# A change to a kernel

A Trainium2 kernel in raw Bass. Each change is traced through the code before it is run; then its result is given, and at the end why.

## The inputs

From the reference program:

~~~python
kernel_name = 'mk_conv_preact_d4_conv_nchw2048_r4_1588b6'
~~~

The reference program's inputs, by name, type and shape:

~~~text
x: float32 [4, 512, 16, 32]
L0_conv_gate_w: float32 [8, 512]
L0_conv_w1: float32 [8, 1024, 512]
L0_conv_w2: float32 [8, 512, 1024]
L0_conv_w3: float32 [8, 1024, 512]
L1_conv_w3: float32 [512, 1, 3]
L1_conv_w7: float32 [512, 1, 7]
L1_conv_w15: float32 [512, 1, 15]
L1_conv_w_mix: float32 [32, 96]
L2_conv_w3: float32 [512, 1, 3]
L2_conv_w7: float32 [512, 1, 7]
L2_conv_w15: float32 [512, 1, 15]
L2_conv_w_mix: float32 [32, 96]
L3_conv_w3: float32 [512, 1, 3]
L3_conv_w7: float32 [512, 1, 7]
L3_conv_w15: float32 [512, 1, 15]
L3_conv_w_mix: float32 [32, 96]
~~~

## The kernel

This version passes the check below. Parts that the changes do not touch are left out, as marked.

~~~python
import concourse.bass as bass
from concourse import mybir
from contextlib import ExitStack
P = 128
BATCH, SEQ, D, F, E = 4, 512, 512, 1024, 8
QUARTERS = SEQ // P
TILES = BATCH * QUARTERS
TOKENS = BATCH * SEQ
TOP_K = 2
KD = D // P
KF = F // P
GROUP = SEQ // 32
GROUP_LANES = GROUP // QUARTERS
EPS = 1e-5
MAX_BLOCKS = (TOP_K * TOKENS + E * (P - 1)) // P
STRIDE = 2
META = 4
ROW = D + META
LOW = -3.0e38
FREE = 1
LAYERS, HEADS, HD = 3, 16, 32
SCALES = (3, 7, 15)
HEAD_IN = len(SCALES) * HD
PHASES = QUARTERS
PAIR = 2
PT = PAIR * QUARTERS
LEAD = 4
CHUNK_STARTS = [0, 128, 256, 64, 192, 448, 384, 320]
CHUNKS = len(CHUNK_STARTS)
XW = D + 64
def head_place(h):
    start = HEAD_IN * h % D
    begin = start // P * P if start % P <= P - HEAD_IN else (start - 64) // P * P + 64
    return CHUNK_STARTS.index(begin), start - begin
def head_taps(h):
    return SCALES[min((HEAD_IN * h + HEAD_IN - 1) // D, 2)]
CHUNK_HEADS = [[h for h in range(HEADS) if head_place(h)[0] == c] for c in range(CHUNKS)]
ORDER = [h for hs in CHUNK_HEADS for h in hs]
# ... lines 39 to 42 left out
MIX_COLS = _at
TAPS = max(SCALES)
MIX_MAX = TAPS * HD
EARLY = 6
def build(nc, x, gate_wT, w13T, w2T, taps, mixT, out):
    f32, f32r, i32, u32 = mybir.dt.float32, mybir.dt.float32r, mybir.dt.int32, mybir.dt.uint32
    ALU, ACT, AX = mybir.AluOpType, mybir.ActivationFunctionType, mybir.AxisListType
    slots_x = nc.dram_tensor("slots_x", [(MAX_BLOCKS + 1 + E) * P, ROW], f32).ap()
    acc = nc.dram_tensor("acc", [TOKENS + P, D], f32).ap()
    with ExitStack() as ctx:
        def sb(name, shape):
            return ctx.enter_context(nc.sbuf_tensor(name, shape, f32))
        ident = sb("ident", [P, P])
        group_mean = sb("group_mean", [P, P])
        taps_sb = sb("taps_sb", [P, LAYERS + 1, HEADS, TAPS])
        mix_sb = sb("mix_sb", [P, LAYERS + 1, 2, HD])
        taps_in = ctx.enter_context(nc.semaphore("taps_in"))
        experts_part(nc, x, gate_wT, w13T, w2T, slots_x, acc, ident, group_mean, taps, mixT, taps_sb, mix_sb, taps_in)
        conv_part(nc, acc, out, ident, group_mean, taps_sb, mix_sb, taps_in)
def wait_apart(eng, semaphore, value, counter):
    eng.wait_ge(semaphore, value)
    eng.sem_inc(counter, 1)
def experts_part(nc, x, gate_wT, w13T, w2T, slots_x, acc, ident, group_mean, taps, mixT, taps_sb, mix_sb, taps_in):
    f32, f32r, i32, u32 = mybir.dt.float32, mybir.dt.float32r, mybir.dt.int32, mybir.dt.uint32
    ALU, ACT, AX = mybir.AluOpType, mybir.ActivationFunctionType, mybir.AxisListType
    x_rows = x.rearrange("b (p q) h w -> b p q (h w)", q=QUARTERS)
    with ExitStack() as ctx:
        def sb(name, shape, dt=f32):
            return ctx.enter_context(nc.sbuf_tensor(name, shape, dt))
        def ps(name, shape):
            return ctx.enter_context(nc.psum_tensor(name, shape, f32))
        def sem(name):
            return ctx.enter_context(nc.semaphore(name))
        w13_raw = sb("w13_raw", [P, KD, 2, F])
        w13_hi = sb("w13_hi", [P, KD, 2, F], f32r)
        w13_lo = sb("w13_lo", [P, KD, 2, F], f32r)
        w2_raw = sb("w2_raw", [P, KF, D])
        w2_hi = sb("w2_hi", [P, KF, D], f32r)
        w2_lo = sb("w2_lo", [P, KF, D], f32r)
        rows = sb("rows", [P, TILES, ROW])
        block_row = sb("block_row", [P, D])
        xT_hi = sb("xT_hi", [P, KD, P], f32r)
        xT_lo = sb("xT_lo", [P, KD, P], f32r)
        silu = sb("silu", [P, F])
        hidden = sb("hidden", [P, F])
        hT_hi = sb("hT_hi", [P, KF, P], f32r)
        hT_lo = sb("hT_lo", [P, KF, P], f32r)
        y_row = sb("y_row", [P, ROW])
        meta = sb("meta", [P, META])
        my_slot = sb("my_slot", [P, 1])
        weight = sb("weight", [P, 1])
        gate_sb = sb("gate_sb", [P, KD, E])
        early_w2 = w2_raw[:, :, :].rearrange("p k n -> p (k n)")
        gate_xT = early_w2.rearrange("p (s k n) -> p s k n", s=2, k=KD)
        place = early_w2.rearrange("p (g i s) -> p g i s", g=2, s=P)
        pad_row = y_row[:, :]
        bn = sb("bn", [P, BATCH, QUARTERS, 6])
        mv = sb("mv", [P, BATCH, 2])
        gmv = sb("gmv", [P, BATCH, 2])
        dev = sb("dev", [P, BATCH, 2])
        rstd = sb("rstd", [P, BATCH, 4])
        ids = sb("ids", [P, TILES], i32)
        pad_id = sb("pad_id", [P, 1], i32)
        rev = sb("rev", [P, E])
        thresholds = sb("thresholds", [P, TILES])
        eq, score, pick1, pick2, lg2, mask, slot = (
            hidden[:, n * P:(n + 1) * P].rearrange("p (i e) -> p i e", e=E) for n in range(7))
        both_picks, both_slots = (hidden[:, n * P:(n + 2) * P].rearrange("p (j i e) -> p j i e", j=TOP_K, e=E) for n in (2, 0))
        logits_T = hidden[0:E, :].rearrange("e (s n) -> e s n", s=2)
        restart, totals, running = (
            silu[:, n * P:(n + 1) * P].rearrange("p (e i) -> p e i", i=TILES) for n in range(3))
        from_here, ones, slot_row = (silu[:, n * P:(n + 1) * P] for n in range(3, 6))
        best = silu[:, 6 * P:7 * P].rearrange("p (n i) -> p n i", n=8)
        over = silu[:, 7 * P:8 * P].rearrange("p (e n) -> p e n", e=E)
        nblocks = sb("nblocks", [P, 4, E])
        slot_id = sb("slot_id", [P, TOP_K, TILES], i32)
        table = sb("table", [1, E + 3], i32)
        spans = sb("spans", [P, 3, TILES // STRIDE])
        spare = sb("spare", [P, E])
        pad_slot = sb("pad_slot", [P, 3, E + 1])
        pad_slot_id = sb("pad_slot_id", [P, E + 1], i32)
        xT_ps = ps("xT_ps", [P, 512])
        gate_ps = ps("gate_ps", [P, 2, 512])
        up_ps = ps("up_ps", [P, 2, 512])
        hT_ps = ps("hT_ps", [P, KF, P])
        y_ps = ps("y_ps", [P, 512])
        gate_banks = [gate_ps[:, n, :] for n in range(2)] + [
            hT_ps[:, n * 4:n * 4 + 4, :].rearrange("p k n -> p (k n)") for n in range(2)]
        x_in = [sem(f"x_in{b}") for b in range(BATCH)]
        gate_in = sem("gate_in")
        acc_ready = sem("acc_ready")
        consts = sem("consts")
        pool_step = sem("pool_step")
        d_step = sem("d_step")
        averaged = sem("averaged")
        stat_ps = sem("stat_ps")
        centred = sem("centred")
        rooted = sem("rooted")
        normed = sem("normed")
        gxT_ps = sem("gxT_ps")
        gxT_sb = sem("gxT_sb")
        gate_done = sem("gate_done")
        logits_T_ok = sem("logits_T_ok")
        logits = sem("logits")
        ranks = sem("ranks")
        mask_ready = sem("mask_ready")
        gap_ready = sem("gap_ready")
        exped = sem("exped")
        table_ready = sem("table_ready")
        running_ready = sem("running_ready")
        spans_ready = sem("spans_ready")
# ... lines 154 to 182 left out
        def load_w13(eng, e, k):
            eng.dma_start(w13_raw[:, k], w13T[bass.ds(e, 1), k].rearrange("o p t n -> (o p) t n"))\
               .then_inc(w13_in[k], 16)
        def load_w2(eng, e, half):
            k = slice(half * KF // 2, (half + 1) * KF // 2)
            eng.dma_start(w2_raw[:, k], w2T[bass.ds(e, 1), :, k].rearrange("o p t n -> (o p) t n"))\
               .then_inc(w2_in[half], 16)
        def last_block_of(eng, e):
            return eng.value_load(table[0:1, bass.ds(e, 1)], min_val=0, max_val=MAX_BLOCKS - 1)
        def all_blocks(eng, new_expert, body, after_first):
            def one_expert(e, first, last):
                if not isinstance(e, int):
                    new_expert(e, first)
                body(e, first, True)
                after_first(e, first)
                with eng.If(last > first):
                    with eng.Fori(first + 1, last + 1) as g:
                        body(e, g, False)
            one_expert(0, 0, last_block_of(eng, 0))
            with eng.Fori(1, E) as e:
                one_expert(e, last_block_of(eng, e - 1) + 1, last_block_of(eng, e))
        @block.sync
        def _(sp):
            for b in range(BATCH):
                sp.dma_start(rows[:, b * QUARTERS:(b + 1) * QUARTERS, 0:D], x_rows[b]).then_inc(x_in[b], 16)
            for k in range(KD):
                load_w13(sp, 0, k)
# ... lines 210 to 227 left out
        def _(pool):
            steps = [0]
            def step(ins):
                steps[0] += 1
                ins.then_inc(pool_step, 1)
                pool.wait_ge(pool_step, steps[0])
# ... lines 234 to 284 left out
            for j in range(TOP_K):
                for i in range(TILES):
                    pool.indirect_dma_start(
                        out=slots_x[:, :], out_offset=bass.IndirectOffsetOnAxis(slot_id[:, j, i:i + 1].bitcast(u32), 0),
                        in_=rows[:, i, :], in_offset=None).then_inc(scattered, 16)
            def pad(e):
                pool.indirect_dma_start(
                    out=slots_x[:, :], out_offset=bass.IndirectOffsetOnAxis(pad_slot_id[:, e:e + 1].bitcast(u32), 0),
                    in_=pad_row, in_offset=None).then_inc(pads_in, 16)
            pool.wait_ge(pad_slots_ready, 1)
            for e in range(3):
                pad(e)
            pool.wait_ge(scattered, 16 * TOP_K * TILES)
            pool.wait_ge(pads_in, 16 * 3)
            pool.dma_start(block_row[:, :], slots_x[2 * P:3 * P, 0:D]).then_inc(row_in, 16)
            for e in range(3, E + 1):
                pad(e)
            pool.wait_ge(pads_in, 16 * (E + 1))
            pool.wait_ge(acc_ready, 32)
            def add_block(g):
                wait_apart(pool, y_ok, g + 1 + FREE, passed)
                pool.indirect_dma_start(
                    out=acc[:, :], out_offset=bass.IndirectOffsetOnAxis(meta[:, 0:1].bitcast(u32), 0),
                    in_=y_row[:, 0:D], in_offset=None, compute_op=ALU.add).then_inc(added, 16)
                wait_apart(pool, added, 16 * (g + 1), passed)
            def weigh_block(g):
                pool.dma_start(meta[:, :], slots_x[bass.ds(g * P, P), D:ROW]).then_inc(meta_in, 16)
                wait_apart(pool, meta_in, 16 * (g + 1), passed)
                nc.gpsimd.tensor_scalar(weight[:, :], meta[:, 1:2], my_slot[:, :], meta[:, 3:4],
                                        ALU.is_equal, ALU.mult).then_inc(w_step, 1)
                wait_apart(pool, w_step, 2 * g + 1, passed)
                nc.gpsimd.tensor_scalar(my_slot[:, :], my_slot[:, :], float(P), None, ALU.add).then_inc(w_step, 1)
                nc.gpsimd.tensor_tensor(weight[:, :], weight[:, :], meta[:, 2:3], ALU.add).then_inc(weight_ok, 1)
                wait_apart(pool, w_step, 2 * g + 2, passed)
                wait_apart(pool, weight_ok, g + 1, passed)
            def body(e, g, first):
                if isinstance(g, int):
                    return
                with pool.If(g > 1):
                    pool.wait_ge(xT_done, g + 1)
                    pool.dma_start(block_row[:, :], slots_x[bass.ds((g + 1) * P, P), 0:D]).then_inc(row_in, 16)
                    add_block(g - 2)
                weigh_block(g - 1)
            all_blocks(pool, lambda e, g: None, body, lambda e, g: None)
            g = last_block_of(pool, E - 1)
            add_block(g - 1)
            weigh_block(g)
            add_block(g)
            pool.wait_ge(row_in, 16 * g)
        @block.scalar
        def _(act):
            act.sem_inc(y_ok, FREE)
            act.dma_start(gate_sb[:, :, :], gate_wT).then_inc(gate_in, 16)
            def root(b):
                act.wait_ge(rooted, 2 * b + 1)
                nc.scalar.activation(rstd[:, b, 1:2], rstd[:, b, 0:1], ACT.Sqrt).then_inc(rooted, 1)
            def copy_gate_xT(b):
                if b >= 2:
                    act.wait_ge(gate_done, b - 1)
                for k in range(KD):
                    act.wait_ge(gxT_ps, KD * b + k + 1)
                    nc.scalar.activation(gate_xT[:, b % 2, k, :], gate_banks[k], ACT.Copy).then_inc(gxT_sb, 1)
            def copy_logits_T(b):
                act.wait_ge(gate_done, b + 1)
                if b >= 2:
                    act.wait_ge(logits, b - 1)
                nc.scalar.activation(logits_T[:, b % 2, :], xT_ps[0:E, :], ACT.Copy).then_inc(logits_T_ok, 1)
            for b in range(BATCH):
                root(b)
                if b:
                    copy_logits_T(b - 1)
                copy_gate_xT(b)
            copy_logits_T(BATCH - 1)
            act.wait_ge(gap_ready, 1)
            nc.scalar.activation(best[:, 3, :], best[:, 2, :], ACT.Exp).then_inc(exped, 1)
            def split_w13(e, g0):
                for k in range(KD):
                    act.wait_ge(w13_in[k], 16 * (e + 1))
                    if not isinstance(e, int):
                        act.wait_ge(up_done, g0 * KD + (k + 1 - KD))
                    nc.scalar.activation(w13_hi[:, k], w13_raw[:, k], ACT.Copy).then_inc(w13_hi_ok, 1)
            def split_w2(e, g0):
                if not isinstance(e, int):
                    act.wait_ge(down_done, g0 + FREE)
                for half in range(2):
                    act.wait_ge(w2_in[half], 16 * (e + 1))
                    k = slice(half * KF // 2, (half + 1) * KF // 2)
                    nc.scalar.activation(w2_hi[:, k], w2_raw[:, k], ACT.Copy).then_inc(w2_hi_ok, 1)
            def xT_high(g):
                act.wait_ge(xT_done, g + 1)
                nc.scalar.activation(xT_hi[:, :, :].rearrange("p a n -> p (a n)"), xT_ps[:, :], ACT.Copy).then_inc(xT_hi_ok, 1)
            def hT_high(g):
                act.wait_ge(hT_done, g + 1)
                act.wait_ge(down_done, g + FREE)
                nc.scalar.activation(hT_hi[:, :, :], hT_ps[:, :, :], ACT.Copy).then_inc(hT_hi_ok, 1)
            def weigh_y(g):
                act.wait_ge(down_done, g + 1 + FREE)
                act.wait_ge(weight_ok, g + 1)
                nc.scalar.activation(y_row[:, 0:D], y_ps[:, :], ACT.Copy, scale=weight[:, :]).then_inc(y_ok, 1)
            def body(e, g, first):
                if not isinstance(g, int):
                    with act.If(g > 1):
                        weigh_y(g - 2)
                    hT_high(g - 1)
                act.wait_ge(up_done, KD * (g + 1))
                if not isinstance(g, int):
                    act.wait_ge(hidden_ok, g)
                nc.scalar.activation(silu[:, :].rearrange("p (a n) -> p a n", a=2), gate_ps[:, :, :], ACT.Silu).then_inc(silu_ok, 1)
                xT_high(g + 1)
# ... lines 394 to 402 left out
        def _(dve):
            steps = [0]
            def step(ins):
                steps[0] += 1
                ins.then_inc(d_step, 1)
                dve.wait_ge(d_step, steps[0])
            def flush():
                dve.wait_ge(d_step, steps[0])
            def count(ins):
                steps[0] += 1
                ins.then_inc(d_step, 1)
            def lane_statistics(b):
                dve.wait_ge(x_in[b], 16)
                for q in range(QUARTERS):
                    count(nc.vector.bn_stats(bn[:, b, q, :], rows[:, b * QUARTERS + q, 0:D]))
                flush()
                nc.vector.bn_aggr(mv[:, b, :], bn[:, b, :, :].rearrange("p q s -> p (q s)")).then_inc(averaged, 1)
            def deviation(b):
                dve.wait_ge(stat_ps, 2 * b + 1)
                step(nc.vector.tensor_copy(gmv[:, b, :], up_ps[:, 0, 2 * b:2 * b + 2]))
                step(nc.vector.tensor_scalar(dev[:, b, 0:1], mv[:, b, 0:1], gmv[:, b, 0:1], None, ALU.subtract))
                nc.vector.tensor_tensor(dev[:, b, 1:2], dev[:, b, 0:1], dev[:, b, 0:1], ALU.mult).then_inc(centred, 1)
            def variance(b):
                dve.wait_ge(stat_ps, 2 * b + 2)
                nc.vector.tensor_scalar(rstd[:, b, 0:1], up_ps[:, 1, b:b + 1], gmv[:, b, 1:2], EPS, ALU.add, ALU.add).then_inc(rooted, 1)
            def normalise(b):
                dve.wait_ge(rooted, 2 * b + 2)
                step(nc.vector.reciprocal(rstd[:, b, 2:3], rstd[:, b, 1:2]))
                r = rows[:, b * QUARTERS:(b + 1) * QUARTERS, 0:D]
                nc.vector.tensor_scalar(r, r, gmv[:, b, 0:1], rstd[:, b, 2:3], ALU.subtract, ALU.mult).then_inc(normed, 1)
            for b in range(BATCH):
                lane_statistics(b)
                if b:
                    variance(b - 1)
                deviation(b)
                if b:
                    normalise(b - 1)
            variance(BATCH - 1)
            normalise(BATCH - 1)
            bc = [P, TILES, E]
            dve.wait_ge(consts, 2)
            dve.wait_ge(logits, BATCH)
            lg = y_ps[:, 0:TILES * E].rearrange("p (i e) -> p i e", e=E)
            def pick(source, top, which, onehot):
                step(nc.vector.tensor_reduce(best[:, top, :], source, axis=AX.X, op=ALU.max))
                step(nc.vector.tensor_tensor(eq[:, :, :], source, best[:, top, :, None].to_broadcast(bc), ALU.is_equal))
                step(nc.vector.tensor_tensor(score[:, :, :], eq[:, :, :], rev[:, None, :].to_broadcast(bc), ALU.mult))
                step(nc.vector.tensor_reduce(best[:, which, :], score[:, :, :], axis=AX.X, op=ALU.max))
                step(nc.vector.tensor_tensor(onehot, score[:, :, :], best[:, which, :, None].to_broadcast(bc), ALU.is_equal))
            pick(lg, 0, 6, pick1[:, :, :])
            step(nc.vector.scalar_tensor_tensor(lg2[:, :, :], pick1[:, :, :], LOW, lg, ALU.mult, ALU.add))
            pick(lg2[:, :, :], 1, 7, pick2[:, :, :])
            nc.vector.tensor_tensor(mask[:, :, :], pick1[:, :, :], pick2[:, :, :], ALU.add).then_inc(mask_ready, 1)
            nc.vector.tensor_tensor(best[:, 2, :], best[:, 1, :], best[:, 0, :], ALU.subtract).then_inc(gap_ready, 1)
            dve.wait_ge(exped, 1)
            step(nc.vector.tensor_scalar(best[:, 4, :], best[:, 3, :], 1.0, None, ALU.add))
            step(nc.vector.reciprocal(best[:, 5, :], best[:, 4, :]))
            step(nc.vector.tensor_tensor(rows[:, :, D + 2], best[:, 3, :], best[:, 5, :], ALU.mult))
            count(nc.vector.tensor_tensor(rows[:, :, D + 3], best[:, 5, :], rows[:, :, D + 2], ALU.subtract))
            count(nc.vector.tensor_copy(rows[:, :, D].bitcast(i32), ids[:, :]))
            dve.wait_ge(ranks, 2)
            step(nc.vector.tensor_copy(totals[:, :, :], hT_ps[:, 4, :].rearrange("p (i e) -> p e i", e=E)))
            step(nc.vector.tensor_tensor_scan(running[:, :, :].rearrange("p e i -> p (e i)"),
                                              restart[:, :, :].rearrange("p e i -> p (e i)"),
                                              totals[:, :, :].rearrange("p e i -> p (e i)"), 0.0, ALU.mult, ALU.add))
            step(nc.vector.tensor_tensor(over[:, :, :], running[:, :, TILES - 1:TILES].to_broadcast([P, E, TILES]),
                                         thresholds[:, None, :].to_broadcast([P, E, TILES]), ALU.is_gt))
            step(nc.vector.tensor_reduce(nblocks[:, 0, :], over[:, :, :], axis=AX.X, op=ALU.add))
            step(nc.vector.tensor_tensor_scan(nblocks[:, 1, :], ones[:, 0:E], nblocks[:, 0, :], 0.0, ALU.mult, ALU.add))
            step(nc.vector.tensor_tensor(nblocks[:, 2, :], nblocks[:, 1, :], nblocks[:, 0, :], ALU.subtract))
            nc.vector.tensor_scalar(table[0:1, 0:E], nblocks[0:1, 1, :], 1.0, None, ALU.subtract).then_inc(table_ready, 1)
            step(nc.vector.tensor_scalar(nblocks[:, 3, :], nblocks[:, 2, :], float(P), None, ALU.mult))
            step(nc.vector.tensor_tensor(running[:, :, :], running[:, :, :], nblocks[:, 3, :, None].to_broadcast([P, E, TILES]), ALU.add))
            dve.sem_inc(running_ready, 1)
            step(nc.vector.tensor_tensor(slot[:, :, :], running[:, :, :].rearrange("p e i -> p i e"),
                                         hT_ps[:, 0, :].rearrange("p (i e) -> p i e", e=E), ALU.subtract))
            step(nc.vector.tensor_tensor(both_slots, slot[:, None, :, :].to_broadcast([P, TOP_K, TILES, E]), both_picks, ALU.mult))
            step(nc.vector.tensor_reduce(best[:, 6:8, :], both_slots, axis=AX.X, op=ALU.add))
            count(nc.vector.tensor_copy(slot_id[:, :, :], best[:, 6:8, :]))
            count(nc.vector.tensor_copy(rows[:, :, D + 1], best[:, 6, :]))
            flush()
            dve.sem_inc(rows_ready, 1)
            def find_places(g, slots):
                nc.vector.tensor_tensor(place[:, g], slot_row[:, None, :].to_broadcast([P, TILES, P]),
                                        slots[:, :, None].to_broadcast([P, TILES, P]), ALU.is_equal).then_inc(place_ok, 1)
            step(nc.vector.tensor_tensor(best[:, 4, :], best[:, 6, :], best[:, 7, :], ALU.min))
            find_places(0, best[:, 4, :])
            def block_1_and_pads():
                step(nc.vector.tensor_scalar(best[:, 0:2, :], best[:, 6:8, :], float(P), -LOW, ALU.is_lt, ALU.mult))
                step(nc.vector.tensor_tensor(best[:, 0:2, :], best[:, 0:2, :], best[:, 6:8, :], ALU.add))
                step(nc.vector.tensor_tensor(best[:, 2, :], best[:, 0, :], best[:, 1, :], ALU.min))
                step(nc.vector.tensor_scalar(best[:, 2, :], best[:, 2, :], float(P), None, ALU.subtract))
                find_places(1, best[:, 2, :])
                behind, beyond, shift = (pad_slot[:, n, 0:E] for n in range(3))
                step(nc.vector.tensor_scalar(behind, running[:, :, TILES - 1], my_slot[:, :], None, ALU.add))
                step(nc.vector.scalar_tensor_tensor(beyond, nblocks[:, 1, :], float(P), behind, ALU.mult, ALU.is_le))
                step(nc.vector.tensor_tensor(shift, spare[:, :], behind, ALU.subtract))
                step(nc.vector.tensor_tensor(shift, shift, beyond, ALU.mult))
                step(nc.vector.tensor_tensor(behind, behind, shift, ALU.add))
                step(nc.vector.tensor_scalar(pad_slot[:, 0, E:E + 1], nblocks[:, 1, E - 1:E], float(P), my_slot[:, :], ALU.mult, ALU.add))
                nc.vector.tensor_copy(pad_slot_id[:, :], pad_slot[:, 0, :]).then_inc(pad_slots_ready, 1)
            def split_w13(e, g0, chunks=range(KD)):
                for k in chunks:
                    dve.wait_ge(w13_hi_ok, KD * e + (k + 1))
                    nc.vector.tensor_tensor(w13_lo[:, k], w13_raw[:, k], w13_hi[:, k].bitcast(f32),
                                            ALU.subtract).then_inc(w13_ok, 1)
            def split_w2(e, g0):
                for half in range(2):
                    dve.wait_ge(w2_hi_ok, 2 * e + (half + 1))
                    k = slice(half * KF // 2, (half + 1) * KF // 2)
                    nc.vector.tensor_tensor(w2_lo[:, k], w2_raw[:, k], w2_hi[:, k].bitcast(f32),
                                            ALU.subtract).then_inc(w2_ok, 1)
            def xT_low(g):
                dve.wait_ge(xT_hi_ok, g + 1)
                nc.vector.tensor_tensor(xT_lo[:, :, :].rearrange("p a n -> p (a n)"), xT_ps[:, :],
                                        xT_hi[:, :, :].rearrange("p a n -> p (a n)").bitcast(f32), ALU.subtract).then_inc(xT_ok, 1)
            def hT_low(g):
                dve.wait_ge(hT_hi_ok, g + 1)
                nc.vector.tensor_tensor(hT_lo[:, :, :], hT_ps[:, :, :], hT_hi[:, :, :].bitcast(f32),
                                        ALU.subtract).then_inc(hT_ok, 1)
            def body(e, g, first):
                if not isinstance(g, int):
                    hT_low(g - 1)
                dve.wait_ge(silu_ok, g + 1)
                if not isinstance(g, int):
                    dve.wait_ge(hT_done, g)
                nc.vector.tensor_tensor(hidden[:, :].rearrange("p (a n) -> p a n", a=2),
                                        silu[:, :].rearrange("p (a n) -> p a n", a=2), up_ps[:, :, :],
                                        ALU.mult).then_inc(hidden_ok, 1)
                xT_low(g + 1)
            split_w13(0, 0, range(KD // 2))
            block_1_and_pads()
            xT_low(0)
            split_w13(0, 0, range(KD // 2, KD))
            all_blocks(dve, split_w13, body, split_w2)
            hT_low(last_block_of(dve, E - 1))
        @block.tensor
        def _(pe):
            pe.sem_inc(down_done, FREE)
            pe.wait_ge(pool_step, 5)
            def group_means(b):
                pe.wait_ge(averaged, b + 1)
                nc.tensor.matmul(up_ps[:, 0, 2 * b:2 * b + 2], group_mean[:, :], mv[:, b, :], start=True, stop=True).then_inc(stat_ps, 1)
            def group_deviation(b):
                pe.wait_ge(centred, b + 1)
                nc.tensor.matmul(up_ps[:, 1, b:b + 1], group_mean[:, :], dev[:, b, 1:2], start=True, stop=True).then_inc(stat_ps, 1)
            def transpose_batch(b):
                pe.wait_ge(normed, b + 1)
                for k in range(KD):
                    if b:
                        pe.wait_ge(gxT_sb, KD * (b - 1) + k + 1)
                    for q in range(QUARTERS):
                        last = nc.tensor.transpose(gate_banks[k][:, q * P:(q + 1) * P],
                                                   rows[:, b * QUARTERS + q, k * P:(k + 1) * P], ident[:, :])
                    last.then_inc(gxT_ps, 1)
            def gate_product(b):
                if b:
                    pe.wait_ge(logits_T_ok, b)
                for k in range(KD):
                    pe.wait_ge(gxT_sb, KD * b + k + 1)
                    last = nc.tensor.matmul(xT_ps[0:E, :], gate_sb[:, k, :], gate_xT[:, b % 2, k, :],
                                            start=(k == 0), stop=(k == KD - 1))
                last.then_inc(gate_done, 1)
            def transpose_logits(b):
                pe.wait_ge(logits_T_ok, b + 1)
                for q in range(QUARTERS):
                    i = b * QUARTERS + q
                    last = nc.tensor.transpose(y_ps[:, i * E:(i + 1) * E], logits_T[:, b % 2, q * P:(q + 1) * P], ident[0:E, 0:E])
                last.then_inc(logits, 1)
            group_means(0)
            group_deviation(0)
            group_means(1)
            group_deviation(1)
            pe.wait_ge(gate_in, 16)
            for b in range(BATCH):
                transpose_batch(b)
                if b + 2 < BATCH:
                    group_means(b + 2)
                if b:
                    transpose_logits(b - 1)
                gate_product(b)
                if b + 2 < BATCH:
                    group_deviation(b + 2)
            transpose_logits(BATCH - 1)
            pe.wait_ge(mask_ready, 1)
            pe.wait_ge(consts, 1)
            pe.wait_ge(pool_step, 7)
            nc.tensor.matmul(hT_ps[:, 0, :], from_here, mask[:, :, :].rearrange("p i e -> p (i e)"), start=True, stop=True).then_inc(ranks, 1)
            nc.tensor.matmul(hT_ps[:, 4, :], ones, mask[:, :, :].rearrange("p i e -> p (i e)"), start=True, stop=True).then_inc(ranks, 1)
            pe.wait_ge(spans_ready, 1)
            end_0, first_1, end_1 = (
                pe.value_load(table[0:1, E + n:E + n + 1], min_val=0, max_val=TILES // STRIDE) for n in range(3))
            def gather(g, begin, end):
                pe.wait_ge(place_ok, g + 1)
                if g:
                    pe.wait_ge(xT_ok, g)
                def nothing(start):
                    return nc.tensor.matmul(xT_ps[:, :], rows[0:1, 0, 0:P], pad_row[0:1, 0:KD * P], start=start, stop=not start)
                def group_of_tiles(n):
                    for i in range(n * STRIDE, (n + 1) * STRIDE):
                        for k in range(KD):
                            nc.tensor.matmul(xT_ps[:, k * P:(k + 1) * P], rows[:, i, k * P:(k + 1) * P], place[:, g, i, :],
                                             start=False, stop=False)
                nothing(True)
                for n in range(TILES // STRIDE):
                    if n == 0 and begin is None:
                        group_of_tiles(n)
                    elif n == 0:
                        with pe.If(begin < 1):
                            group_of_tiles(n)
                    elif begin is None:
                        with pe.If(end > n - 1):
                            group_of_tiles(n)
                    else:
                        with pe.If(end > n - 1):
                            with pe.If(begin < n + 1):
                                group_of_tiles(n)
                nothing(False).then_inc(xT_done, 1)
            def next_rows(g):
                pe.wait_ge(row_in, 16 * g)
                for k in range(KD):
                    last = nc.tensor.transpose(xT_ps[:, k * P:(k + 1) * P], block_row[:, k * P:(k + 1) * P], ident[:, :])
                last.then_inc(xT_done, 1)
            def down(g, w2_count):
                pe.wait_ge(y_ok, g + FREE)
                pe.wait_ge(w2_ok, w2_count)
                pe.wait_ge(hT_hi_ok, g + 1)
                for k in range(KF):
                    for b in (w2_hi, w2_lo):
                        nc.tensor.matmul(y_ps[:, :], hT_hi[:, k, :], b[:, k, :], start=(k == 0 and b is w2_hi), stop=False)
                pe.wait_ge(hT_ok, g + 1)
                for k in range(KF):
                    last = nc.tensor.matmul(y_ps[:, :], hT_lo[:, k, :], w2_hi[:, k, :], start=False, stop=(k == KF - 1))
                last.then_inc(down_done, 1)
            def body(e, g, first):
                pe.wait_ge(xT_ok, g + 1)
                for k in range(KD):
                    pe.wait_ge(w13_ok, KD * e + (k + 1))
                    for a, b in ((xT_hi, w13_hi), (xT_hi, w13_lo), (xT_lo, w13_hi)):
                        for t, o in ((0, gate_ps), (1, up_ps)):
                            for n in range(2):
                                last = nc.tensor.matmul(o[:, n, :], a[:, k, :], b[:, k, t, n * 512:(n + 1) * 512],
                                                        start=(k == 0 and a is xT_hi and b is w13_hi),
                                                        stop=(k == KD - 1 and a is xT_lo))
                    last.then_inc(up_done, 1)
                if isinstance(g, int):
                    gather(1, first_1, end_1)
# ... lines 650 to 654 left out
                for k in range(KF):
                    last = nc.tensor.transpose(hT_ps[:, k, :], hidden[:, k * P:(k + 1) * P], ident[:, :])
                last.then_inc(hT_done, 1)
            pe.wait_ge(table_ready, 1)
            gather(0, None, end_0)
            all_blocks(pe, lambda e, g: None, body, lambda e, g: None)
            down(last_block_of(pe, E - 1), 2 * E)
def conv_part(nc, acc, out, ident, group_mean, taps_sb, mix_sb, taps_in):
    f32, f32r = mybir.dt.float32, mybir.dt.float32r
    ALU, ACT = mybir.AluOpType, mybir.ActivationFunctionType
    acc_rows = acc[0:TOKENS, :].rearrange("(b p q) n -> b p q n", p=P, q=QUARTERS)
    out_rows = out.rearrange("b (p q) h w -> b p q (h w)", q=QUARTERS)
    STATS, CENTRED, ROOTED, FIRST_CHUNK, NORM_STEPS = 10, 13, 14, 17, 21
    with ExitStack() as ctx:
        def sb(name, shape, dt=f32):
            return ctx.enter_context(nc.sbuf_tensor(name, shape, dt))
        def ps(name, shape):
            return ctx.enter_context(nc.psum_tensor(name, shape, f32))
        def sem(name):
            return ctx.enter_context(nc.semaphore(name))
# ... lines 675 to 714 left out
        def middle(t, h):
            at = MIX_AT[h] + (PHASES - 1) * HD
            return t[:, at:at + head_taps(h) * HD]
        @block.sync
        def _(sp):
# ... lines 720 to 722 left out
            for b in range(PAIR, BATCH):
                sp.dma_start(tokens[:, b * QUARTERS:(b + 1) * QUARTERS, :], acc_rows[b]).then_inc(rest_in, 16)
            last = CHUNKS * (2 * LAYERS - 1) + FREE
            sp.wait_ge(summed, last)
            for b in range(PAIR):
                sp.dma_start(out_rows[b], tokens[:, b * QUARTERS:(b + 1) * QUARTERS, :]).then_inc(stored, 16)
            late = sorted(h for hs in CHUNK_HEADS[-2:] for h in hs)
            runs = [list(zip([0] + [(h + 1) * HD for h in late], [h * HD for h in late] + [D]))]
            runs += [[(h * HD, (h + 1) * HD) for h in hs] for hs in CHUNK_HEADS[-2:]]
            stores = PAIR
            for chunks, columns in zip((CHUNKS - 2, CHUNKS - 1, CHUNKS), runs):
                sp.wait_ge(summed, last + chunks)
                for b in range(PAIR, BATCH):
                    for begin, end in columns:
                        if begin < end:
                            sp.dma_start(out_rows[b, :, :, begin:end],
                                         tokens[:, b * QUARTERS:(b + 1) * QUARTERS, begin:end]).then_inc(stored, 16)
                            stores += 1
            sp.wait_ge(stored, 16 * stores)
        @block.gpsimd
        def _(pool):
            for i in range(2):
                nc.gpsimd.memset(ch_hi[i][:, :, :, 0:LEAD].bitcast(f32), 0.0).then_inc(zeroed, 1)
                nc.gpsimd.memset(ch_lo[i][:, :, :, 0:LEAD].bitcast(f32), 0.0).then_inc(zeroed, 1)
            for h in ORDER:
                for t in (mix_hi, mix_lo):
                    k = head_taps(h)
                    for at in (MIX_AT[h], MIX_AT[h] + (PHASES - 1 + k) * HD):
                        nc.gpsimd.memset(t[:, at:at + (PHASES - 1) * HD].bitcast(f32), 0.0).then_inc(zeroed, 1)
        def layers(eng, stage):
            with eng.Fori(0, LAYERS) as l:
                for pair in range(2):
                    stage(l, pair)
        @block.scalar
        def _(act):
            def root(s):
                act.wait_ge(norm_step, NORM_STEPS * s + ROOTED)
                nc.scalar.activation(std[:, :], var[:, :], ACT.Sqrt).then_inc(root_ok, 1)
            def high(s, c):
                act.wait_ge(chT_done, CHUNKS * s + (c + 1))
                nc.scalar.activation(ch_hi[c % 2][:, :, :, LEAD:].rearrange("p b q n -> p (b q) n"),
                                     chT_ps[:, :, :], ACT.Copy).then_inc(ch_hi_ok, 1)
            def mix_high(l, o):
                h = ORDER[o]
                act.wait_ge(product_ok, HEADS * l + (o + 1))
                nc.scalar.activation(middle(mix_hi, h), product[o % 4][:, 0:head_taps(h) * HD], ACT.Copy).then_inc(mix_hi_ok, 1)
            def evacuate(s, o):
                act.wait_ge(head_done, HEADS * s + (o + 1) + FREE)
                act.wait_ge(back_done, CHUNKS * s + o // 2 + FREE)
                nc.scalar.activation(mixed[:, o % 2, :], mixed_ps[o % 2][:, 0:PAIR * P], ACT.Copy).then_inc(mixed_ok, 1)
            def stage(l, pair):
                s = 2 * l + pair
# ... lines 775 to 801 left out
        def _(dve):
            def stats(s, pair, b):
                for q in range(QUARTERS):
                    if s is None and q % 2 == 0:
                        dve.wait_ge(half_in[2 * b + q // 2], 16)
                    nc.vector.bn_stats(bn[:, b, q, :], tokens[:, pair * PT + b * QUARTERS + q, :]).then_inc(norm_step, 1)
            def aggregate(s):
                wait_apart(dve, norm_step, NORM_STEPS * s + 8, passed)
                for b in range(PAIR):
                    nc.vector.bn_aggr(mv[:, b, :], bn[:, b, :, :].rearrange("p q s -> p (q s)")).then_inc(norm_step, 1)
            def deviate(s):
                dve.wait_ge(stat_done, 2 * s + 1)
                nc.vector.tensor_copy(gmv[:, :, :].rearrange("p b s -> p (b s)"), stat_ps[:, 0:4]).then_inc(norm_step, 1)
                dve.wait_ge(norm_step, NORM_STEPS * s + 11)
                nc.vector.tensor_tensor(dev[:, :], mv[:, :, 0], gmv[:, :, 0], ALU.subtract).then_inc(norm_step, 1)
                dve.wait_ge(norm_step, NORM_STEPS * s + 12)
                nc.vector.tensor_tensor(dev2[:, :], dev[:, :], dev[:, :], ALU.mult).then_inc(norm_step, 1)
            def variance(s):
                dve.wait_ge(stat_done, 2 * s + 2)
                nc.vector.scalar_tensor_tensor(var[:, :], stat2_ps[:, 0:2], EPS, gmv[:, :, 1], ALU.add, ALU.add).then_inc(norm_step, 1)
            def normalise(s, pair):
                dve.wait_ge(root_ok, s + 1)
                nc.vector.reciprocal(rstd[:, :], std[:, :]).then_inc(norm_step, 1)
                dve.wait_ge(norm_step, NORM_STEPS * s + 15)
                dve.wait_ge(chT_done, CHUNKS * s)
                for at, n in ((0, P), (P, D - P), (D, XW - D)):
                    for b in range(PAIR):
                        t0 = b * QUARTERS
                        source = at % D
                        nc.vector.tensor_scalar(norm[:, t0:t0 + QUARTERS, at:at + n],
                                                tokens[:, pair * PT + t0:pair * PT + t0 + QUARTERS, source:source + n],
                                                gmv[:, b, 0:1], rstd[:, b:b + 1], ALU.subtract, ALU.mult).then_inc(norm_step, 1)
            def low(s, c):
                dve.wait_ge(ch_hi_ok, CHUNKS * s + (c + 1))
                nc.vector.tensor_tensor(ch_lo[c % 2][:, :, :, LEAD:].rearrange("p b q n -> p (b q) n"), chT_ps[:, :, :],
                                        ch_hi[c % 2][:, :, :, LEAD:].rearrange("p b q n -> p (b q) n").bitcast(f32),
                                        ALU.subtract).then_inc(ch_ok, 1)
            def add_back(s, pair, c):
                dve.wait_ge(back_done, CHUNKS * s + (c + 1) + FREE)
                for j, h in enumerate(CHUNK_HEADS[c]):
                    t = tokens[:, pair * PT:(pair + 1) * PT, h * HD:(h + 1) * HD]
                    ins = nc.vector.tensor_tensor(t, t, back_ps[:, j, :, :].rearrange("p b (q d) -> p (b q) d", d=HD), ALU.add)
                ins.then_inc(summed, 1)
            def mix_product(l, o):
# ... lines 846 to 856 left out
                nc.vector.tensor_tensor(product[o % 4][:, 0:k * HD].rearrange("p (k d) -> p k d", d=HD), a, b,
                                        ALU.mult).then_inc(product_ok, 1)
            def mix_low(l, o):
                h = ORDER[o]
                dve.wait_ge(mix_hi_ok, HEADS * l + (o + 1))
                nc.vector.tensor_tensor(middle(mix_lo, h), product[o % 4][:, 0:head_taps(h) * HD],
                                        middle(mix_hi, h).bitcast(f32), ALU.subtract).then_inc(mix_ok, 1)
# ... lines 864 to 924 left out
        def _(pe):
            def mean_over_groups(s, second):
                pe.wait_ge(norm_step, NORM_STEPS * s + (CENTRED if second else STATS))
                if second:
                    ins = nc.tensor.matmul(stat2_ps[:, 0:PAIR], group_mean[:, :], dev2[:, :], start=True, stop=True)
                else:
                    ins = nc.tensor.matmul(stat_ps[:, 0:2 * PAIR], group_mean[:, :], mv[:, :, :].rearrange("p b s -> p (b s)"), start=True, stop=True)
                ins.then_inc(stat_done, 1)
            def transpose_chunk(c):
                at = CHUNK_STARTS[c]
                for i in range(PT):
                    last = nc.tensor.transpose(chT_ps[:, i, :], norm[:, i, at:at + P], ident[:, :])
                last.then_inc(chT_done, 1)
            def head(l, s, o):
                h = ORDER[o]
# ... lines 940 to 944 left out
                for r in shifts:
                    a, q = r // PHASES, r % PHASES
                    at = MIX_AT[h] + (PHASES - 1 - r) * HD
                    for w, x in ((mix_hi, ch_hi), (mix_hi, ch_lo), (mix_lo, ch_hi)):
                        last = nc.tensor.matmul(res, w[:, at:at + P], x[c % 2][:, :, q, LEAD + a:LEAD + a + P],
                                                start=(r == shifts[0] and w is mix_hi and x is ch_hi),
                                                stop=(r == shifts[-1] and w is mix_lo))
                last.then_inc(head_done, 1)
            def back(s, c):
                pe.wait_ge(summed, CHUNKS * s + c + FREE)
                pe.wait_ge(mixed_ok, HEADS * s + (2 * c + 4))
                for j in range(2):
                    for b in range(PAIR):
                        last = nc.tensor.transpose(back_ps[:, j, b, :], mixed[:, j, b * P:(b + 1) * P], ident[:, :])
                last.then_inc(back_done, 1)
            def stage(l, pair):
                s = 2 * l + pair
# ... lines 962 to 990 left out
_OUT = (BATCH, SEQ, 16, 32)
def kernel(**inputs):
# ... lines 993 to 1014 left out
    args = [nc.dram_tensor(k, v.shape, mybir.dt.from_np(v.dtype), kind="ExternalInput").ap() for k, v in arrays.items()]
    out = nc.dram_tensor("out", _OUT, mybir.dt.float32, kind="ExternalOutput").ap()
# ... lines 1017 to 1019 left out
~~~

## The check

Each version is built for the chip and then run in the instruction-level simulator with its race detector on. The run must end, and the outputs must be finite and agree with the reference within bounds. A version can fail by a data race, a semaphore race, a deadlock, NaN or inf, wrong values, a read of memory that it has not written, or a refusal by the build. The simulator fills memory that was never written with NaN and refuses most reads of bytes that still belong to an earlier tile. The race detector takes semaphore waits and drains, with what follows from them, as order. Queue order serves between TensorE's matmuls and transposes, except in the row-tile case below; on another engine it does not order a compute instruction's write after an earlier compute instruction's read, whatever the distance. It also counts as data races, when nothing orders them, two engines on one PSUM bank and 32-partition quadrant, reads included; two matmuls from different row tiles of one tiling mode into one bank and quadrant; and two Pool instructions in which different Q7 cores both read or both write the same 16 partitions, the cores being counted from each operand's start partition. A wait on an engine's compute instruction covers its earlier compute instructions. Most reads of SBUF or PSUM bytes last written under another tensor's name are refused, padding included.

## Change 1, to the kernel above

~~~diff
--- before.py
+++ after.py
@@ -81,6 +81,7 @@
         w2_lo = sb("w2_lo", [P, KF, D], f32r)
         rows = sb("rows", [P, TILES, ROW])
         block_row = sb("block_row", [P, D])
+        logits_T = block_row[0:E, :]
         xT_hi = sb("xT_hi", [P, KD, P], f32r)
         xT_lo = sb("xT_lo", [P, KD, P], f32r)
         silu = sb("silu", [P, F])
@@ -108,7 +109,6 @@
         eq, score, pick1, pick2, lg2, mask, slot = (
             hidden[:, n * P:(n + 1) * P].rearrange("p (i e) -> p i e", e=E) for n in range(7))
         both_picks, both_slots = (hidden[:, n * P:(n + 2) * P].rearrange("p (j i e) -> p j i e", j=TOP_K, e=E) for n in (2, 0))
-        logits_T = hidden[0:E, :].rearrange("e (s n) -> e s n", s=2)
         restart, totals, running = (
             silu[:, n * P:(n + 1) * P].rearrange("p (e i) -> p e i", i=TILES) for n in range(3))
         from_here, ones, slot_row = (silu[:, n * P:(n + 1) * P] for n in range(3, 6))
@@ -346,9 +346,9 @@
                     nc.scalar.activation(gate_xT[:, b % 2, k, :], gate_banks[k], ACT.Copy).then_inc(gxT_sb, 1)
             def copy_logits_T(b):
                 act.wait_ge(gate_done, b + 1)
-                if b >= 2:
-                    act.wait_ge(logits, b - 1)
-                nc.scalar.activation(logits_T[:, b % 2, :], xT_ps[0:E, :], ACT.Copy).then_inc(logits_T_ok, 1)
+                if b:
+                    act.wait_ge(logits, b)
+                nc.scalar.activation(logits_T, xT_ps[0:E, :], ACT.Copy).then_inc(logits_T_ok, 1)
             for b in range(BATCH):
                 root(b)
                 if b:
@@ -432,27 +432,25 @@
                 nc.vector.tensor_scalar(r, r, gmv[:, b, 0:1], rstd[:, b, 2:3], ALU.subtract, ALU.mult).then_inc(normed, 1)
             for b in range(BATCH):
                 lane_statistics(b)
-                if b:
-                    variance(b - 1)
                 deviation(b)
-                if b:
-                    normalise(b - 1)
-            variance(BATCH - 1)
-            normalise(BATCH - 1)
-            bc = [P, TILES, E]
+                variance(b)
+                normalise(b)
             dve.wait_ge(consts, 2)
-            dve.wait_ge(logits, BATCH)
             lg = y_ps[:, 0:TILES * E].rearrange("p (i e) -> p i e", e=E)
-            def pick(source, top, which, onehot):
-                step(nc.vector.tensor_reduce(best[:, top, :], source, axis=AX.X, op=ALU.max))
-                step(nc.vector.tensor_tensor(eq[:, :, :], source, best[:, top, :, None].to_broadcast(bc), ALU.is_equal))
-                step(nc.vector.tensor_tensor(score[:, :, :], eq[:, :, :], rev[:, None, :].to_broadcast(bc), ALU.mult))
-                step(nc.vector.tensor_reduce(best[:, which, :], score[:, :, :], axis=AX.X, op=ALU.max))
-                step(nc.vector.tensor_tensor(onehot, score[:, :, :], best[:, which, :, None].to_broadcast(bc), ALU.is_equal))
-            pick(lg, 0, 6, pick1[:, :, :])
-            step(nc.vector.scalar_tensor_tensor(lg2[:, :, :], pick1[:, :, :], LOW, lg, ALU.mult, ALU.add))
-            pick(lg2[:, :, :], 1, 7, pick2[:, :, :])
-            nc.vector.tensor_tensor(mask[:, :, :], pick1[:, :, :], pick2[:, :, :], ALU.add).then_inc(mask_ready, 1)
+            def pick(source, top, which, onehot, t):
+                bc = [P, t.stop - t.start, E]
+                step(nc.vector.tensor_reduce(best[:, top, t], source[:, t], axis=AX.X, op=ALU.max))
+                step(nc.vector.tensor_tensor(eq[:, t, :], source[:, t], best[:, top, t, None].to_broadcast(bc), ALU.is_equal))
+                step(nc.vector.tensor_tensor(score[:, t, :], eq[:, t, :], rev[:, None, :].to_broadcast(bc), ALU.mult))
+                step(nc.vector.tensor_reduce(best[:, which, t], score[:, t, :], axis=AX.X, op=ALU.max))
+                step(nc.vector.tensor_tensor(onehot[:, t], score[:, t, :], best[:, which, t, None].to_broadcast(bc), ALU.is_equal))
+            for first_batch, end_batch in ((0, BATCH - 1), (BATCH - 1, BATCH)):
+                dve.wait_ge(logits, end_batch)
+                t = slice(first_batch * QUARTERS, end_batch * QUARTERS)
+                pick(lg, 0, 6, pick1, t)
+                step(nc.vector.scalar_tensor_tensor(lg2[:, t, :], pick1[:, t, :], LOW, lg[:, t], ALU.mult, ALU.add))
+                pick(lg2, 1, 7, pick2, t)
+                nc.vector.tensor_tensor(mask[:, t, :], pick1[:, t, :], pick2[:, t, :], ALU.add).then_inc(mask_ready, 1)
             nc.vector.tensor_tensor(best[:, 2, :], best[:, 1, :], best[:, 0, :], ALU.subtract).then_inc(gap_ready, 1)
             dve.wait_ge(exped, 1)
             step(nc.vector.tensor_scalar(best[:, 4, :], best[:, 3, :], 1.0, None, ALU.add))
@@ -555,36 +553,37 @@
                         last = nc.tensor.transpose(gate_banks[k][:, q * P:(q + 1) * P],
                                                    rows[:, b * QUARTERS + q, k * P:(k + 1) * P], ident[:, :])
                     last.then_inc(gxT_ps, 1)
-            def gate_product(b):
-                if b:
+            def gate_product(b, chunks):
+                if b and 0 in chunks:
                     pe.wait_ge(logits_T_ok, b)
-                for k in range(KD):
+                for k in chunks:
                     pe.wait_ge(gxT_sb, KD * b + k + 1)
                     last = nc.tensor.matmul(xT_ps[0:E, :], gate_sb[:, k, :], gate_xT[:, b % 2, k, :],
                                             start=(k == 0), stop=(k == KD - 1))
-                last.then_inc(gate_done, 1)
+                if KD - 1 in chunks:
+                    last.then_inc(gate_done, 1)
             def transpose_logits(b):
                 pe.wait_ge(logits_T_ok, b + 1)
                 for q in range(QUARTERS):
                     i = b * QUARTERS + q
-                    last = nc.tensor.transpose(y_ps[:, i * E:(i + 1) * E], logits_T[:, b % 2, q * P:(q + 1) * P], ident[0:E, 0:E])
+                    last = nc.tensor.transpose(y_ps[:, i * E:(i + 1) * E], logits_T[:, q * P:(q + 1) * P], ident[0:E, 0:E])
                 last.then_inc(logits, 1)
             group_means(0)
             group_deviation(0)
-            group_means(1)
-            group_deviation(1)
             pe.wait_ge(gate_in, 16)
             for b in range(BATCH):
                 transpose_batch(b)
-                if b + 2 < BATCH:
-                    group_means(b + 2)
+                gate_product(b, [0])
+                if b + 1 < BATCH:
+                    group_means(b + 1)
+                gate_product(b, [1])
+                if b + 1 < BATCH:
+                    group_deviation(b + 1)
                 if b:
                     transpose_logits(b - 1)
-                gate_product(b)
-                if b + 2 < BATCH:
-                    group_deviation(b + 2)
+                gate_product(b, range(2, KD))
             transpose_logits(BATCH - 1)
-            pe.wait_ge(mask_ready, 1)
+            pe.wait_ge(mask_ready, 2)
             pe.wait_ge(consts, 1)
             pe.wait_ge(pool_step, 7)
             nc.tensor.matmul(hT_ps[:, 0, :], from_here, mask[:, :, :].rearrange("p i e -> p (i e)"), start=True, stop=True).then_inc(ranks, 1)
~~~

### Trace

1. The hunks.
- Hunks 1 and 2: `logits_T` leaves `hidden[0:E, :]` (two halves) and becomes `block_row[0:E, :]`, one [8, 512] buffer.
- Hunk 3: `copy_logits_T` waits `logits >= b` for b ≥ 1 and writes the single buffer from `xT_ps[0:E, :]`.
- Hunk 4: VectorE runs statistics, deviation, variance and normalise per batch in sequence. The pick runs twice: tiles 0:12 after `logits >= 3`, tiles 12:16 after `logits >= 4`. `mask_ready` gets two increments. Touches `y_ps`, `up_ps`, `best`, `hidden` views.
- Hunk 5: `gate_product` is split into chunks [0], [1], [2, 3]. `group_means(b + 1)` and `group_deviation(b + 1)` go between them. `transpose_logits(b - 1)` comes before chunks 2 and 3. TensorE waits `mask_ready >= 2`.

2. Does the new order deadlock? ScalarE order is unchanged: root(b), copy_logits_T(b-1), copy_gate_xT(b).
- Start: DVE statistics(0) gives averaged=1; means(0) gives stat_ps=1; deviation(0) gives centred=1; group_deviation(0) gives stat_ps=2; variance(0) gives rooted=1; root(0) gives rooted=2; normalise(0) gives normed=1.
- b=0: transpose_batch(0) gives gxT_ps 1..4, copy_gate_xT(0) gives gxT_sb 1..4. Chunk 0 runs, means(1) needs averaged 2, which needs only `x_in[1]`: stat_ps=3. Chunk 1, then group_deviation(1) after centred=2: stat_ps=4. Chunks 2, 3: gate_done=1. variance(1) rooted=3, root(1) rooted=4, normed=2.
- b=1: copy_logits_T(0) needs gate_done 1 only: logits_T_ok=1. transpose_batch(1) needs normed 2 and gxT_sb 1..4. copy_gate_xT(1) gives gxT_sb 5..8. stat_ps 5, 6 follow; transpose_logits(0) gives logits=1; gate_done=2.
- b=2: root(2) needs rooted 5, from variance(2) after stat_ps 6: met in trip 1. copy_logits_T(1) needs gate_done 2 and logits 1, both from trip 1. copy_gate_xT(2) needs gate_done 1. stat_ps 7, 8; transpose_logits(1) gives logits=2; gate_done=3.
- b=3: copy_logits_T(2) needs gate_done 3, logits 2: logits_T_ok=3. transpose_logits(2) gives logits=3; chunks 2, 3 give gate_done=4. copy_logits_T(3) gives logits_T_ok=4; transpose_logits(3) gives logits=4.
Every wait is fed from an earlier point, so no cycle appears.

3. Can a wait be met by a different increment? `stat_ps` still counts means(b) as 2b+1 and deviation(b) as 2b+2. `rooted` alternates: variance(b+1) follows `dve.wait_ge(rooted, 2 * b + 2)`, and root(b) waits 2b+1. `gate_done` rises once per batch through `if KD - 1 in chunks`. Both `mask_ready` increments come from VectorE, and TensorE waits for the full 2. Whether the Pool or SP queue also waits on `mask_ready` lies in lines left out. The printed counts are unambiguous.

4. The single `logits_T` buffer. Write b overwrites what transpose_logits(b-1) read; `act.wait_ge(logits, b)` orders it. Read b follows `pe.wait_ge(logits_T_ok, b + 1)`. All 512 columns on 8 partitions are written under `block_row` before the first read. The later DMA into `block_row` follows `pool.wait_ge(pad_slots_ready, 1)`, incremented by VectorE after `logits >= 4`. That chain covers the last transpose. The operand is SBUF fp32 at partition 0, legal as before.

5. `xT_ps` accumulation. Chunk 0 has `start=True`, chunk 3 `stop=True`. The matmuls in between write `up_ps` banks and the `y_ps` bank, which are separate tensors of whole banks, so no `first_mm` clears the `xT_ps` bits. Chunk 0 of batch b overwrites what copy_logits_T(b-1) read; `pe.wait_ge(logits_T_ok, b)` guards it. Chunks 1 to 3 follow in TensorE queue order.

6. `up_ps` banks. means(b+1) writes bank 0, last read by the copy in deviation(b). group_deviation(b) waited `centred >= b+1` earlier on TensorE, and that increment follows the copy's `step`. group_deviation(b+1) writes bank 1, last read by variance(b). It waits `centred >= b+2`, incremented by a later VectorE instruction than variance(b), which the wait covers. variance(b) reading bank 1 can overlap means(b+1), but that is bank 0. deviation(b+1) reads bank 0 after stat_ps 2b+3; the next bank 0 write, means(b+2), follows the `centred` wait. These pairs are ordered.

7. VectorE neighbours. deviation(b) reads `mv` after stat_ps 2b+1, which follows `averaged`. variance(b) reads `gmv`, written under a `step`. normalise(b) waits rooted 2b+2. `gate_banks` and `gate_xT` keep their waits; `gate_done >= b - 1` still marks the final read of that half.

8. `y_ps` is [128, 512] fp32, 2 KiB per partition, one bank. `lg` is its columns 0:128. After `dve.wait_ge(logits, 3)` the first pass reads columns 0:96 three times: `tensor_reduce(best[:, top, t], source[:, t]...)`, the `is_equal`, and the `scalar_tensor_tensor` with `lg[:, t]`. All use 128 partitions. transpose_logits(3) writes `y_ps[:, 96:128]` on 128 partitions, since the input is [8, 128] and the output [128, 8].

9. Is that write ordered against those reads? In one direction: the reads wait for logits 3, from transpose_logits(2); transpose_logits(3) gives 4, so the reads do not follow it. In the other: before transpose_logits(3) TensorE waits on `gxT_sb` 15, 16 and `logits_T_ok >= 4`. Those come from ScalarE after gxT_ps, gate_done 4 and logits 3. Their newest VectorE ancestor is normed=4, which precedes the first pick. `pe.wait_ge(mask_ready, 2)` comes only after transpose_logits(3). `consts` and `d_step` add nothing: TensorE waits on no `d_step` here. The removed `dve.wait_ge(logits, BATCH)` was the line that kept all reads behind all writes.

10. Do disjoint columns help? The Trainium skill's page "PSUM — Partial Sum Buffer" states that two engines on one bank and 32-partition quadrant collide even at disjoint columns, and that guarding must go by bank and quadrant rather than address. Both accesses span all four quadrants of the `y_ps` bank. The check counts such a pair as a data race, and the missing order holds on every schedule.

11. Remaining places. The second pass follows `logits >= 4` and reads `y_ps` safely. The slices of `eq`, `score`, `pick1`, `pick2`, `lg2`, `mask` and `best` for 0:12 and 12:16 are disjoint, and each step waits. `bc` is [128, 12, 8] then [128, 4, 8], matching the operands. `best[:, 2, :]` reads rows 0 and 1 after both passes' steps. Each instruction has at most one PSUM tensor input. With `logits_T` out of `hidden`, the early pick no longer overlaps it. No space is added.

12. Weighing. No deadlock, semaphore ambiguity or build refusal shows in the printed lines. The one fault found is the unordered pair of step 9: VectorE reads of `y_ps` columns 0:96 against the TensorE transposes into columns 96:128 of the same bank. The forecast is a data race reported as a PSUM bank conflict, met in the gating phase before any output is formed.

Verdict before the run: it fails with a data race (chance of passing: 4 in 100).

### Result

The version failed with a data race.

~~~text
PsumBankConflict: PSUM bank conflict (core 0): PE WRITE(y_ps) and the earlier DVE READ(y_ps) both use PSUM bank 7, partitions 0-31, and nothing orders them: the earlier instruction is DVE instruction #50 and engine PE is only synchronized with DVE instructions through #44.
Prior Instruction I-978 : DVE TensorScalarPtr wait:S[d_step]>=33 out=[dt.float32@hidden_set+512:[[1024, 128], [1, 96]]] in=[dt.float32@hidden_set+256:[[1024, 128], [1, 96]], -300000000000000000000000000000000000000, dt.float32@y_ps_set:[[512, 128], [1, 96]]] op0=AluOpType.mult reverse0=False op1=AluOpType.add reverse1=False apply_transpose=False is_tensor_scalar_addr=False is_scalar_tensor_tensor=True is_tensor_tensor_scan=False negate_second_output=False  update:S[d_step]++1
Current Instruction I-1393 :  PE Matmult wait:S[logits_T_ok]>=4 out=[dt.float32@y_ps_set+96:[[512, 128], [1, 8]]] in=[dt.float32@ident_set:[[128, 8], [1, 8]], dt.float32@block_row_set:[[512, 8], [1, 128]]] start_tensor_calc=True stop_tensor_calc=True is_transpose=True tile_size=(32, 128) tile_position=(0, 0) 
~~~

## Trying a fix

Step 9 found this. PE I-1393 is `transpose_logits(3)` writing `y_ps` from column 96; DVE I-978, the `scalar_tensor_tensor`, reads columns 0:96. PE knows DVE through #44, the read is #50. A separate bank keeps the early pick; making PE wait would delay the last transposes.

~~~diff
--- before.py
+++ after.py
@@ -437,5 +437,4 @@
                 normalise(b)
             dve.wait_ge(consts, 2)
-            lg = y_ps[:, 0:TILES * E].rearrange("p (i e) -> p i e", e=E)
             def pick(source, top, which, onehot, t):
                 bc = [P, t.stop - t.start, E]
@@ -445,6 +444,7 @@
                 step(nc.vector.tensor_reduce(best[:, which, t], score[:, t, :], axis=AX.X, op=ALU.max))
                 step(nc.vector.tensor_tensor(onehot[:, t], score[:, t, :], best[:, which, t, None].to_broadcast(bc), ALU.is_equal))
-            for first_batch, end_batch in ((0, BATCH - 1), (BATCH - 1, BATCH)):
+            for first_batch, end_batch, bank in ((0, BATCH - 1, y_ps[:, :]), (BATCH - 1, BATCH, up_ps[:, 0, :])):
                 dve.wait_ge(logits, end_batch)
+                lg = bank[:, 0:TILES * E].rearrange("p (i e) -> p i e", e=E)
                 t = slice(first_batch * QUARTERS, end_batch * QUARTERS)
                 pick(lg, 0, 6, pick1, t)
@@ -565,7 +565,8 @@
             def transpose_logits(b):
                 pe.wait_ge(logits_T_ok, b + 1)
+                bank = up_ps[:, 0, :] if b == BATCH - 1 else y_ps[:, :]
                 for q in range(QUARTERS):
                     i = b * QUARTERS + q
-                    last = nc.tensor.transpose(y_ps[:, i * E:(i + 1) * E], logits_T[:, q * P:(q + 1) * P], ident[0:E, 0:E])
+                    last = nc.tensor.transpose(bank[:, i * E:(i + 1) * E], logits_T[:, q * P:(q + 1) * P], ident[0:E, 0:E])
                 last.then_inc(logits, 1)
             group_means(0)
~~~

The last transposes now write bank 0 of `up_ps`. Its last statistics read precedes `normed` 4, which TensorE awaited in `transpose_batch(3)`. The second pick reads it after `logits` 4, and `mask_ready` 2 orders the expert matmuls behind both picks. Only written columns 96:128 are read, and no PSUM is added. A left-out line that relies on the first `mask_ready` increment, or touches `hidden` early, is the main remaining risk. Chance of passing: 87 in 100.

The patched version passed the check.

The run confirms that no unordered pair is left for the check; the patched version was not run on a chip. The patch cures the fault: batch 3's transposes and the second pick share `up_ps` bank 0, while the first pick keeps `y_ps`. It adds no wait and gives up no overlap or part of the change. The forecast's doubt about `mask_ready` and `hidden` guessed at left-out lines; the pass shows no such fault.

## Why change 1 failed

The rule is that two engines may not use one PSUM bank and 32-partition quadrant without an order between them, disjoint columns included. The check states it, and so does the Trainium skill's page "PSUM — Partial Sum Buffer". Before the change, `dve.wait_ge(logits, BATCH)` gave that order.

A chip would be harmed whenever the accesses overlap in time: the same page reports error status 1004 and mostly wrong data for colliding reads (not run for this kernel).

The trace in hindsight. The forecast was right, and steps 8 to 10 decided it; they hold. One sentence of step 6 is false, with no effect on the forecast: `variance(b)` cannot overlap means(b+1), because TensorE issues `group_means(b + 1)` after `transpose_batch(b)`, whose `pe.wait_ge(normed, b + 1)` already follows `variance(b)`. Step 3 left open whether left-out Pool or SP lines wait on `mask_ready`. The patched version keeps both increments and passes in the simulator, so that doubt was no fault for the check. The trace named no second fault, and the run of the patched version showed none.

To carry over. When a wait for all producers is split so that a reader starts on part of a PSUM tile early, check whether TensorE's remaining writes land in the same bank and quadrant. Disjoint columns do not separate them; another bank, another quadrant or a semaphore does.
